# Head of the first superstep: the first three gate chunks run on centred activations, with the reciprocal deviation applied after the matmul

A Trainium2 kernel in raw Bass for eight cores, reviewed for correctness before it was run.

## The reference

~~~python
import numpy as np
import jax
import jax.numpy as jnp
def _softmax(x, axis=-1):
    return jax.nn.softmax(x, axis=axis)
def _gelu(x):
    return jax.nn.gelu(x, approximate=True)
def _silu(x):
    return jax.nn.silu(x)
def _sigmoid(x):
    return jax.nn.sigmoid(x)
def _layernorm(x, axis=-1, eps=1e-5):
    m = jnp.mean(x, axis=axis, keepdims=True)
    v = jnp.var(x, axis=axis, keepdims=True)
    return (x - m) / jnp.sqrt(v + eps)
def _scatter_add(tgt, idx, src, axis=0):
    return tgt.at[idx].add(src)
def _segment_sum(src, seg, n):
    return jax.ops.segment_sum(src, seg, n)
kernel_name = 'mk_recurrent_d1_jaxref_1024_fc2cca'
def setup_inputs(seed: int = 0):
    np.random.seed(seed)
    _w = jnp.asarray
    def _L0_attn_setup():
        import jax, jax.numpy as jnp
        import numpy as np
        import math
        NUM_RFS = 1024
        DIM = 1024
        OUT_DIM = 1024
        B, S = (4, 2048)
        def _rfs(xw, ab, AB, gs):
            dot_products = jnp.einsum('...d,rd->...r', xw, ab[:, None] * gs)
            correction = (0.5 * jnp.sum(xw * xw, axis=-1))[..., None] * (ab * ab)
            return 1.0 / math.sqrt(NUM_RFS) * AB * jnp.exp(dot_products - correction)
        key = jax.random.key(seed)
        k1, k2, k3, k4 = jax.random.split(key, 4)
        x = jax.random.normal(k1, (B, S, DIM), dtype=jnp.float32) * 0.03
        input_weights = jax.random.normal(k2, (OUT_DIM, DIM), dtype=jnp.float32) * 0.03
        xis = jax.random.uniform(k3, (NUM_RFS,), dtype=jnp.float32) * 0.5
        proj_matrix = jax.random.normal(k4, (NUM_RFS, DIM), dtype=jnp.float32)
        return {'x': x, 'input_weights': input_weights, 'xis': xis, 'proj_matrix': proj_matrix}
    _L0_attn_in = _L0_attn_setup()
    def _L0_ffn_setup():
        import jax, jax.numpy as jnp
        import numpy as np
        D_IN, D_HID = (1024, 4096)
        def _ternary(key, shape):
            return jax.random.randint(key, shape, -1, 2).astype(jnp.float32)
        def _tlin(x, w, s):
            return jnp.einsum('bsi,oi->bso', x, w) * s
        key = jax.random.key(seed)
        ks = jax.random.split(key, 12)
        inv = lambda fan: 1.0 / np.sqrt(fan).astype(np.float32)
        return {'x': jax.random.normal(ks[0], (4, 2048, D_IN), dtype=jnp.float32), 'w1_w': _ternary(ks[1], (D_HID, D_IN)), 'w1_s': jax.random.uniform(ks[2], (D_HID,), dtype=jnp.float32) * inv(D_IN), 'w2_w': _ternary(ks[3], (D_HID, D_IN)), 'w2_s': jax.random.uniform(ks[4], (D_HID,), dtype=jnp.float32) * inv(D_IN), 'h1_w': _ternary(ks[5], (D_HID, D_HID)), 'h1_s': jax.random.uniform(ks[6], (D_HID,), dtype=jnp.float32) * inv(D_HID), 'h2_w': _ternary(ks[7], (D_HID, D_HID)), 'h2_s': jax.random.uniform(ks[8], (D_HID,), dtype=jnp.float32) * inv(D_HID), 'w3_w': _ternary(ks[9], (D_IN, D_HID)), 'w3_s': jax.random.uniform(ks[10], (D_IN,), dtype=jnp.float32) * inv(D_HID)}
    _L0_ffn_in = _L0_ffn_setup()
    _d = {
        "L0_attn_x": _L0_attn_in["x"],
        "L0_attn_input_weights": _L0_attn_in["input_weights"],
        "L0_attn_xis": _L0_attn_in["xis"],
        "L0_attn_proj_matrix": _L0_attn_in["proj_matrix"],
        "L0_ffn_w1_w": _L0_ffn_in["w1_w"],
        "L0_ffn_w1_s": _L0_ffn_in["w1_s"],
        "L0_ffn_w2_w": _L0_ffn_in["w2_w"],
        "L0_ffn_w2_s": _L0_ffn_in["w2_s"],
        "L0_ffn_h1_w": _L0_ffn_in["h1_w"],
        "L0_ffn_h1_s": _L0_ffn_in["h1_s"],
        "L0_ffn_h2_w": _L0_ffn_in["h2_w"],
        "L0_ffn_h2_s": _L0_ffn_in["h2_s"],
        "L0_ffn_w3_w": _L0_ffn_in["w3_w"],
        "L0_ffn_w3_s": _L0_ffn_in["w3_s"],
    }
    _x0 = _d["L0_attn_x"]
    _d["L0_attn_x"] = jax.random.normal(jax.random.fold_in(jax.random.key(seed), 1), (4, 4096, 1024), dtype=_x0.dtype)
    del _x0
    return _d
def reference(L0_attn_x, L0_attn_input_weights, L0_attn_xis, L0_attn_proj_matrix, L0_ffn_w1_w, L0_ffn_w1_s, L0_ffn_w2_w, L0_ffn_w2_s, L0_ffn_h1_w, L0_ffn_h1_s, L0_ffn_h2_w, L0_ffn_h2_s, L0_ffn_w3_w, L0_ffn_w3_s):
    def _L0_attn_ref(x, input_weights, xis, proj_matrix):
        import jax, jax.numpy as jnp
        import numpy as np
        import math
        NUM_RFS = 1024
        DIM = 1024
        OUT_DIM = 1024
        B, S = (4, 2048)
        def _rfs(xw, ab, AB, gs):
            dot_products = jnp.einsum('...d,rd->...r', xw, ab[:, None] * gs)
            correction = (0.5 * jnp.sum(xw * xw, axis=-1))[..., None] * (ab * ab)
            return 1.0 / math.sqrt(NUM_RFS) * AB * jnp.exp(dot_products - correction)
        ab = xis
        AB = jnp.exp(xis)
        weights = _rfs(input_weights, ab, AB, proj_matrix)
        feats = _rfs(x, ab, AB, proj_matrix)
        return jnp.einsum('bsr,or->bso', feats, weights)
    def _L0_ffn_ref(x, w1_w, w1_s, w2_w, w2_s, h1_w, h1_s, h2_w, h2_s, w3_w, w3_s):
        import jax, jax.numpy as jnp
        import numpy as np
        D_IN, D_HID = (1024, 4096)
        def _ternary(key, shape):
            return jax.random.randint(key, shape, -1, 2).astype(jnp.float32)
        def _tlin(x, w, s):
            return jnp.einsum('bsi,oi->bso', x, w) * s
        h = jax.nn.silu(_tlin(x, w1_w, w1_s)) * _tlin(x, w2_w, w2_s)
        h = jax.nn.gelu(_tlin(h, h1_w, h1_s), approximate=False)
        h = jax.nn.gelu(_tlin(h, h2_w, h2_s), approximate=False)
        return _tlin(h, w3_w, w3_s)
    x = L0_attn_x
    xn = _layernorm(x, axis=-1)
    s = _L0_attn_ref(xn, L0_attn_input_weights, L0_attn_xis, L0_attn_proj_matrix)
    g = _silu(_L0_ffn_ref(xn, L0_ffn_w1_w, L0_ffn_w1_s, L0_ffn_w2_w, L0_ffn_w2_s, L0_ffn_h1_w, L0_ffn_h1_s, L0_ffn_h2_w, L0_ffn_h2_s, L0_ffn_w3_w, L0_ffn_w3_s))
    x = x + s * g
    return x
~~~

## The kernel before

This version passed the check below.

Parts that the change does not touch are left out, as marked.

~~~python
import contextlib
from collections import deque
import numpy as np
import concourse.bass as bass
import concourse.mybir as mybir
from concourse.bass_utils import run_bass_kernel_spmd
F32 = mybir.dt.float32
BF16 = mybir.dt.bfloat16
AF = mybir.ActivationFunctionType
ALU = mybir.AluOpType
T = 2048
N = 512
TS = 2 * N
NS = T // TS
D = 1024
H = 4096
R = 1024
LN32 = float(np.log(np.sqrt(1024.0)))
EPS = 1e-5
PLAIN = (4, 0)
class Ctr:
    def __init__(self, nc, stack, name):
        self.sem = stack.enter_context(nc.semaphore(name))
        self.n = 0
    def inc(self, instr, k=1):
        instr.then_inc(self.sem, k)
        self.n += k
        return (self, self.n)
def build_nc():
# ... lines 30 to 33 left out
    v = nc.vector
    sc = nc.scalar
    xT = nc.dram_tensor("xT", [D, T], F32, kind="ExternalInput").ap()
    projT = nc.dram_tensor("projT", [D, R], F32, kind="ExternalInput").ap()
    iwT = nc.dram_tensor("iwT", [D, R], F32, kind="ExternalInput").ap()
    w12p = nc.dram_tensor("w12p", [32, 128, 2048], F32, kind="ExternalInput").ap()
    h1p = nc.dram_tensor("h1p", [16, 4, 128, 2048], F32, kind="ExternalInput").ap()
    h2p = nc.dram_tensor("h2p", [16, 4, 128, 2048], F32, kind="ExternalInput").ap()
    w3p = nc.dram_tensor("w3p", [4, 4, 128, 2048], F32, kind="ExternalInput").ap()
    colp = nc.dram_tensor("colp", [128, 144], F32, kind="ExternalInput").ap()
    y = nc.dram_tensor("y", [D, T], F32, kind="ExternalOutput").ap()
    spill = {}
    for s_ in range(NS):
        for nm in ("h1", "h2"):
            for op in ("M3", "M6"):
                spill[s_, nm, op] = nc.dram_tensor(f"spill{s_}{nm}{op}", [128, 14, N], BF16,
                                                   kind="Internal").ap()
    xn_hbm = nc.dram_tensor("xn_hbm", [128, 16 * N], BF16, kind="Internal").ap()
    s_hbm = nc.dram_tensor("s_hbm", [128, 16, N], F32, kind="Internal").ap()
    with contextlib.ExitStack() as stack:
        E = stack.enter_context
        blk = E(nc.sbuf_tensor("blk", [128, 10, 16 * N], BF16)).ap()
        wring = E(nc.sbuf_tensor("wring", [128, 8, 2048], BF16)).ap()
        tmp = E(nc.sbuf_tensor("tmp", [128, 4, N], F32)).ap()
        stg = E(nc.sbuf_tensor("stg", [128, 4, N], BF16)).ap()
        eb = E(nc.sbuf_tensor("eb", [128, 2, N], BF16)).ap()
        cols = E(nc.sbuf_tensor("cols", [128, 144], F32)).ap()
        bias_w = E(nc.sbuf_tensor("bias_w", [128, 8], F32)).ap()
        bias_f = E(nc.sbuf_tensor("bias_f", [128, 8], F32)).ap()
        ab_neg = E(nc.sbuf_tensor("ab_neg", [128, 8], F32)).ap()
        ab_sq = E(nc.sbuf_tensor("ab_sq", [128, 8], F32)).ap()
        ones_d = E(nc.sbuf_tensor("ones_d", [128, 128], BF16)).ap()
        ones_h = E(nc.sbuf_tensor("ones_h", [128, 128], BF16)).ap()
        c_eps = E(nc.sbuf_tensor("c_eps", [128, 1], F32)).ap()
        ab_col = cols[:, 0:8]
        w1s_c = cols[:, 8:40]
        w2s_c = cols[:, 40:72]
        h1s_c = cols[:, 72:104]
        h2s_c = cols[:, 104:136]
        w3s_c = cols[:, 136:144]
        def kt(b, k):
            return blk[:, b, k * N:(k + 1) * N]
        def wide(b):
            return blk[:, b, :].rearrange("p (j c) -> p j c", j=8)
        def f32b(b):
            return blk[:, b, :].bitcast(F32).rearrange("p (j c) -> p j c", j=8)
        p = [E(nc.psum_tensor(f"pb{i}", [128, N], F32)).ap() for i in range(8)]
        cT = Ctr(nc, stack, "cT")
        cV = Ctr(nc, stack, "cV")
        cS = Ctr(nc, stack, "cS")
        cG = Ctr(nc, stack, "cG")
        d_col = Ctr(nc, stack, "d_col")
        d_x = [Ctr(nc, stack, f"d_x{i}") for i in range(8)]
        d_w = [Ctr(nc, stack, f"d_w{i}") for i in range(8)]
        d_stg = [Ctr(nc, stack, f"d_stg{i}") for i in range(4)]
        d_rel = {op: Ctr(nc, stack, f"d_rel{op}") for op in ("M3", "M6")}
        d_xn = Ctr(nc, stack, "d_xn")
        d_iw = Ctr(nc, stack, "d_iw")
        d_pj = Ctr(nc, stack, "d_pj")
        d_xf = [Ctr(nc, stack, f"d_xf{i}") for i in range(16)]
        d_y = [Ctr(nc, stack, f"d_y{i}") for i in range(8)]
        d_s = Ctr(nc, stack, "d_s")
        waited = {}
        def need(eng, *toks):
            for tok in toks:
                if tok is None:
                    continue
                ctr, val = tok
                key = (id(eng), id(ctr))
                if val <= 0 or waited.get(key, 0) >= val:
                    continue
                eng.wait_ge(ctr.sem, val)
                waited[key] = val
        def V(fn, *toks):
            need(v, (cV, cV.n), *toks)
            return cV.inc(fn())
        def S(fn, *toks):
            need(sc, (cS, cS.n), *toks)
            return cS.inc(fn())
        def G(fn, *toks):
            need(g, (cG, cG.n), *toks)
            return cG.inc(fn())
        def now(ctr):
            return (ctr, ctr.n)
        banks = deque((i, None) for i in range(8))
        def take_bank():
            i, tok = banks.popleft()
            need(t, tok)
            return i
        def free_bank(i, tok):
            banks.append((i, tok))
        def mm_group(bk, pairs, onto=False, late_ops={}):
            n = len(pairs)
            ii = None
            for i, (lhs, rhs) in enumerate(pairs):
                need(t, *late_ops.get(i, ()))
                ii = t.matmul(p[bk], lhs, rhs, start=(not onto and i == 0), stop=(i == n - 1),
                              skip_group_check=onto)
            return cT.inc(ii)
        plan = []
        for s_ in range(NS):
            for i in range(32):
                plan.append(("L", (s_, "w12", i, 0), w12p[i]))
                if i % 2 == 1 and i // 2 >= PLAIN[s_]:
                    plan.append(("S", (s_, "w12", i // 2, "sum"), None))
            for nm, src, nr in (("h1", h1p, 16), ("h2", h2p, 16), ("w3", w3p, 4)):
                for r in range(nr):
                    for q in range(4):
                        plan.append(("L", (s_, nm, r, ("a21", "a22", "a11", "a12")[q]), src[r, q]))
                    for q in ("s2", "s5", "s1"):
                        plan.append(("S", (s_, nm, r, q), None))
        plan = deque(plan)
        free_slots = deque((i, ()) for i in range(8))
        slots = {}
        def pump(most=8):
            while plan and free_slots and most:
                most -= 1
                kind, key, src = plan.popleft()
                slot, toks = free_slots.popleft()
                if kind == "L":
                    need(g, *toks)
                    toks = d_w[slot].inc(g.dma_start(wring[:, slot, :], src), 16)
                slots[key] = (slot, toks)
        def give_slot(key, *toks):
            free_slots.append((slots[key][0], toks))
            pump()
        def wtile(key, k):
            return wring[:, slots[key][0], k * 128:(k + 1) * 128]
        col_tok = d_col.inc(sy.dma_start(cols, colp), 16)
        V(lambda: v.memset(ones_d, 1.0 / D))
        V(lambda: v.memset(ones_h, 0.5))
        ones_tok = V(lambda: v.memset(c_eps, EPS))
        need(t, V(lambda: v.memset(eb[:, 0, :], 0.0)))
        V(lambda: v.tensor_scalar_add(bias_w, ab_col, -LN32), col_tok)
        V(lambda: v.tensor_scalar_mul(ab_neg, ab_col, -1.0))
        sq_tok = V(lambda: v.tensor_mul(ab_sq, ab_col, ab_col))
        cols_ready = V(lambda: v.scalar_tensor_tensor(bias_f, ab_sq, -512.0, bias_w,
                                                      op0=ALU.mult, op1=ALU.add), sq_tok)
        ln = {}
        def ln_load(s_, th, b, *toks):
            need(g, *toks)
            xb = wide(b)
            c0 = s_ * TS + th * N
            for jj in range(4):
                ln[th, "x", jj] = d_x[th * 4 + jj].inc(
                    g.dma_start(xb[:, 2 * jj:2 * jj + 2, th * N:(th + 1) * N],
                                xT[jj * 256:(jj + 1) * 256, c0:c0 + N]
                                .rearrange("(j p) c -> p j c", p=128)), 16)
        def ln_square(th, b, bq, jj, *toks):
            js, cs = slice(2 * jj, 2 * jj + 2), slice(th * N, (th + 1) * N)
            ln[th, "sq", jj] = S(lambda: sc.activation(wide(bq)[:, js, cs], wide(b)[:, js, cs],
                                                       AF.Square), ln[th, "x", jj], *toks)
        def ln_stats(th, b, bq, jj):
            xb, xq = wide(b), wide(bq)
            cs = slice(th * N, (th + 1) * N)
            if jj == 0:
                need(t, ones_tok)
                ln[th, "banks"] = (take_bank(), take_bank())
            bm, bv = ln[th, "banks"]
            need(t, ln[th, "sq", jj])
            for j in (2 * jj, 2 * jj + 1):
                t.matmul(p[bm], ones_d, xb[:, j, cs], start=(j == 0), stop=(j == 7))
                ii = t.matmul(p[bv], ones_d, xq[:, j, cs], start=(j == 0), stop=(j == 7))
            if jj == 3:
                ln[th, "q"] = cT.inc(ii)
        def ln_mean(th, f0, f1, f2):
            bm, bv = ln[th, "banks"]
            ln[th, "f"] = (f0, f1, f2)
            a = V(lambda: v.tensor_copy(f0, p[bm]), ln[th, "q"])
            free_bank(bm, a)
            ln[th, "m2"] = S(lambda: sc.activation(f1, f0, AF.Square), a)
        def ln_var(th):
            bm, bv = ln[th, "banks"]
            f0, f1, f2 = ln[th, "f"]
            c = V(lambda: v.tensor_sub(f1, p[bv], f1), ln[th, "m2"])
            free_bank(bv, c)
            ln[th, "var"] = c
        def ln_rstd(th):
            f0, f1, f2 = ln[th, "f"]
            S(lambda: sc.activation(f2, f1, AF.Ln, bias=c_eps[:, 0:1]), ln[th, "var"], ones_tok)
            ln[th, "rstd"] = S(lambda: sc.activation(f2, f2, AF.Exp, scale=-0.5))
        def ln_center(th, b, ft, jj):
            f0 = ln[th, "f"][0]
            js, cs = slice(2 * jj, 2 * jj + 2), slice(th * N, (th + 1) * N)
            V(lambda: v.tensor_sub(ft(jj), wide(b)[:, js, cs],
                                   f0.unsqueeze(1).broadcast_to([128, 2, N])))
        def ln_divide(th, bx, ft, jj):
            f2 = ln[th, "f"][2]
            js, cs = slice(2 * jj, 2 * jj + 2), slice(th * N, (th + 1) * N)
            ln[th, "xn", jj] = V(lambda: v.tensor_mul(wide(bx)[:, js, cs], ft(jj),
                                                      f2.unsqueeze(1).broadcast_to([128, 2, N])),
                                 ln[th, "rstd"])
        def ln_extra(th):
            f2 = ln[th, "f"][2]
            V(lambda: v.scalar_tensor_tensor(eb[:, th, :], f2, 512.0 * EPS, f2,
                                             op0=ALU.mult, op1=ALU.mult), ln[th, "rstd"])
        def input_sum(xnb, bl, i, xs, toks):
            xn = wide(xnb)
            b11, b12 = xn[:, 0:4, 0:N], xn[:, 0:4, N:2 * N]
            b21, b22 = xn[:, 4:8, 0:N], xn[:, 4:8, N:2 * N]
            out = blk[:, bl["out11"] if i < 4 else bl["out22"],
                      i % 4 * 2048:(i % 4 + 1) * 2048].rearrange("p (k c) -> p k c", k=4)
            xs["M2"], xs["M5"] = b11, b22
            xs[("M1", "M4", "M3", "M7", "M6")[i]] = out
            fn, x, y_ = ((v.tensor_add, b11, b22), (v.tensor_sub, b21, b11), (v.tensor_sub, b12, b22),
                         (v.tensor_add, b21, b22), (v.tensor_add, b11, b12))[i]
            toks.append(V(lambda: fn(out, x, y_)))
        def w12_weight_sums(s_, r):
            (sa, ta_), (sb, tb_) = slots[s_, "w12", 2 * r, 0], slots[s_, "w12", 2 * r + 1, 0]
            so, toks = slots[s_, "w12", r, "sum"]
            a11, a12 = wring[:, sa, 0:N], wring[:, sa, N:2 * N]
            a21, a22 = wring[:, sb, 0:N], wring[:, sb, N:2 * N]
            out = lambda i: wring[:, so, i * N:(i + 1) * N]
# ... lines 247 to 249 left out
            V(lambda: v.tensor_sub(a12, a12, a22))
            slots[s_, "w12", r, "sum"] = (so, V(lambda: v.tensor_sub(a21, a21, a11)))
        def w12_stage(s_, xnb, bl, xs, after_row, head, *toks):
            xn = wide(xnb)
            h = {"11": bl["M2"], "22": bl["M5"], "21": bl["M7"], "12": bl["M6"]}
            hv = {}
            gate_n = [0]
            def sums(i0, i1):
                rows = lambda b: blk[:, b, i0 * N:(i1 + 1) * N]
                for op, q in (("M2", "11"), ("M5", "22")):
                    ops_ready[op] = {0: [hv[q, i1 - 1]], i1: [hv[q, i1]]}
                for op, fn in (
                        ("M1", lambda: v.tensor_add(rows(bl["M1"]), rows(h["11"]), rows(h["22"]))),
                        ("M4", lambda: v.tensor_sub(rows(bl["M4"]), rows(h["21"]), rows(h["11"]))),
                        ("M3", lambda: v.tensor_sub(rows(bl["M3"]), rows(h["12"]), rows(h["22"]))),
                        ("M7", lambda: v.tensor_add(rows(h["21"]), rows(h["21"]), rows(h["22"]))),
                        ("M6", lambda: v.tensor_add(rows(h["12"]), rows(h["12"]), rows(h["11"])))):
                    if i0 == 0:
                        ops_ready[op] = {}
                    ops_ready[op][i0] = [V(fn)]
            def silu(half, row, src, tok):
                oc = half * 16 + row
                ts_ = gate_n[0] % 4
                gate_n[0] += 1
                return ts_, S(lambda: sc.activation(stg[:, ts_, :], src, AF.Silu,
                                                    scale=w1s_c[:, oc:oc + 1]),
                              tok, gate_free.get(ts_), now(d_stg[ts_]), col_tok)
            def product(q, row, ts_, a, b2, m2):
                oc = (int(q[0]) - 1) * 16 + row
                a = V(lambda: v.scalar_tensor_tensor(
                    kt(h[q], row), p[b2], w2s_c[:, oc:oc + 1], stg[:, ts_, :],
                    op0=ALU.mult, op1=ALU.mult), m2, a, *toks)
                gate_free[ts_] = a
                free_bank(b2, a)
                hv[q, row] = a
            def gate(i, th, b1, m1, b2, m2):
                row, half = i // 2, i % 2
                ts_, a = silu(half, row, p[b1], m1)
                free_bank(b1, a)
                product(str(half + 1) + str(th + 1), row, ts_, a, b2, m2)
            key = lambda i: (s_, "w12", i, 0)
            def chunk(i, th):
                cs = slice(th * N, (th + 1) * N)
                need(t, slots[key(i)][1])
                b1 = take_bank()
                m1 = mm_group(b1, [(wtile(key(i), k), xn[:, k, cs]) for k in range(8)])
                b2 = take_bank()
                m2 = mm_group(b2, [(wtile(key(i), 8 + k), xn[:, k, cs]) for k in range(8)])
                return i, th, b1, m1, b2, m2
            def head_chunks(n, th, jj, banks_):
                need(t, ln[th, "xn", jj])
                cs = slice(th * N, (th + 1) * N)
                ms = []
                for i in range(n):
                    need(t, slots[key(i)][1])
                    if jj == 0:
                        banks_.append((take_bank(), take_bank()))
                    for w in range(2):
                        for k in (2 * jj, 2 * jj + 1):
                            ii = t.matmul(p[banks_[i][w]], wtile(key(i), 8 * w + k), xn[:, k, cs],
                                          start=(k == 0), stop=(k == 7))
                        if jj == 3:
                            ms.append(cT.inc(ii))
                return [(i, th, banks_[i][0], ms[2 * i], banks_[i][1], ms[2 * i + 1])
                        for i in range(n)] if jj == 3 else None
            def row_plain(first, beside):
                ch = head(chunk, head_chunks, gate)
                for i in range(first):
                    c = ch[i] if i < len(ch) else chunk(i, 1)
                    gate(*c)
                    give_slot(key(i), c[5])
                    for w in beside.get(i, ()):
                        input_sum(xnb, bl, w, xs, xs_toks)
                    if i == 6:
                        w12_weight_sums(s_, PLAIN[s_])
                for i in range(first, 2 * PLAIN[s_]):
                    for th in range(2):
                        c = chunk(i, th)
                        gate(*c)
                    give_slot(key(i), c[5])
            def row(r):
                par = r % 2
                ta, tb = tmp[:, 2 * par, :], tmp[:, 2 * par + 1, :]
                ka, kb, ks = key(2 * r), key(2 * r + 1), (s_, "w12", r, "sum")
                def unit(bk, kw, k0, op, onto=False):
                    need(t, slots[kw][1])
                    return mm_group(bk, [(wtile(kw, k0 + k), xs[op][:, k, :]) for k in range(4)], onto)
                def plain(q):
                    kw = kb if q[0] == "2" else ka
                    cs = slice(0, N) if q[1] == "1" else slice(N, 2 * N)
                    bk = take_bank()
                    return bk, mm_group(bk, [(wtile(kw, 8 + k), xn[:, k, cs]) for k in range(8)])
                bb = take_bank()
                m = unit(bb, ks, 0, "M2")
                copy_tok = S(lambda: sc.copy(ta, p[bb]), m, t_free.get(2 * par))
                ba = take_bank()
                m = unit(ba, ks, 4, "M5")
                rr = V(lambda: v.tensor_add(ta, p[ba], ta), m, copy_tok)
                if r < 15:
                    w12_weight_sums(s_, r + 1)
                z21 = plain("21")
                bc = take_bank()
                m = unit(bc, ks, 8, "M1")
                give_slot(ks, m)
                vv = V(lambda: v.tensor_sub(ta, p[bc], ta), m, rr)
                free_bank(bc, vv)
                for i0, i1 in ((0, 3), (4, 7), (8, 11), (12, 13)):
                    if r == i1 + 1:
# ... lines 358 to 360 left out
                m = unit(bb, kb, 4, "M4", onto=True)
                g21 = silu(1, r, p[bb], m)
                z11 = plain("11")
                need(t, rr)
                m = unit(ba, ka, 0, "M3", onto=True)
                g12 = silu(0, r, p[ba], m)
                z22 = plain("22")
                product("21", r, *g21, *z21)
                after_row(r, 0)
                product("12", r, *g12, *z12)
                after_row(r, 1)
                need(t, g21[1])
                m = unit(bb, ka, 4, "M7", onto=True)
                give_slot(ka, m)
                a = V(lambda: v.tensor_add(tb, p[bb], ta), m, vv, t_free.get(2 * par + 1))
                free_bank(bb, a)
                g11 = silu(0, r, tb, a)
                t_free[2 * par + 1] = g11[1]
                need(t, g12[1])
                m = unit(ba, kb, 0, "M6", onto=True)
                give_slot(kb, m)
                a = V(lambda: v.tensor_add(ta, p[ba], ta), m)
                free_bank(ba, a)
                g22 = silu(1, r, ta, a)
                t_free[2 * par] = g22[1]
                product("11", r, *g11, *z11)
                product("22", r, *g22, *z22)
                after_row(r, 2)
            if head:
                xs, xs_toks = {}, []
                row_plain(8, {3: [0, 1], 4: [2, 3], 5: [4]})
            else:
                xs, xs_toks = xs
            need(t, *xs_toks)
            for r in range(PLAIN[s_], 16):
                row(r)
            sums(14, 15)
        gate_free = {}
        ops_ready = {}
        t_free = {}
        stg_n = [0]
        late = {}
        def weight_sums(s_, nm, r, which):
            a, b = {"s2": ("a21", "a22"), "s5": ("a11", "a12"), "s1": ("a11", "a22")}[which]
            ka, kb, ko = (s_, nm, r, a), (s_, nm, r, b), (s_, nm, r, which)
            so, toks = slots[ko]
            tok = V(lambda: v.tensor_add(wring[:, so, :], wring[:, slots[ka][0], :],
                                         wring[:, slots[kb][0], :]),
                    *toks, slots[ka][1], slots[kb][1])
# ... lines 410 to 414 left out
        def row_group(s_, nm, r, bl, nxt, emit, edge):
# ... lines 416 to 467 left out
            m = unit(ba, "a21", "M6", onto=True)
            give_slot(key("a21"), m)
            a = V(lambda: v.tensor_add(ta, p[ba], ta), m)
            free_bank(ba, a)
            t_free[2 * par] = emit("22", r, ta, a)
            if nxt:
                weight_sums(*nxt, "s1")
            edge_(6, m)
        def hidden_stage(s_, nm, bl, s_col, nxt_nm, first_tok):
# ... lines 477 to 483 left out
            def sums_out(r):
                i = 2 * (r % 2)
                a = V(lambda: v.tensor_sub(stg[:, i + 1, :], stg[:, i, :], kt(o22, r)),
                      o_tok["12", r], o_tok["22", r], now(d_stg[i + 1]))
                need(sy, a)
                d_stg[i + 1].inc(sy.dma_start(spill[s_, nm, "M3"][:, r, :], stg[:, i + 1, :]), 16)
                a = V(lambda: v.tensor_add(stg[:, i, :], stg[:, i, :], kt(o11, r)), o_tok["11", r])
                need(sy, a)
                d_stg[i].inc(sy.dma_start(spill[s_, nm, "M6"][:, r, :], stg[:, i, :]), 16)
            def sums_here(r, src):
                if r == 15:
                    fetch("M6", 2)
                    fetch("M6", 3)
                a = V(lambda: v.tensor_sub(kt(nb["M3"], r), src, kt(o22, r)),
                      o_tok["12", r], o_tok["22", r], end["u1"])
                c = V(lambda: v.tensor_add(kt(nb["M6"], r), src, kt(o11, r)), o_tok["11", r])
                gate_free[2 * (r % 2)] = c
                if r == 15:
                    ops_ready["M3"] = {0: [reload_tok["M3"]], 14: [a]}
                    ops_ready["M6"] = {0: [reload_tok["M6"]], 14: [c]}
            def emit(q, r, src, tok):
                oc = (16 if q[0] == "2" else 0) + r
                if q != "12":
                    dst = kt(bl["out" + q], r)
                    a = S(lambda: sc.activation(dst, src, AF.Gelu, scale=s_col[:, oc:oc + 1]),
                          tok, *first_tok)
                else:
                    i = 2 * (r % 2)
                    a = S(lambda: sc.activation(stg[:, i, :], src, AF.Gelu,
                                                scale=s_col[:, oc:oc + 1]),
                          tok, now(d_stg[i]), gate_free.get(i))
                o_tok[q, r] = a
                if q == "22":
                    if r < 14:
                        late[0] = [lambda: sums_out(r)]
                    else:
                        late[15 - r] = [lambda: sums_here(r, stg[:, 2 * (r % 2), :])]
                return a
            def most(b):
                return blk[:, b, 0:15 * N]
            def whole(b):
                return blk[:, b, :]
            def fetch(op, i, m=None):
                need(sy, m, *([now(d) for d in d_stg] if i == 0 else []))
                ks = slice((0, 4, 8, 11)[i], (4, 8, 11, 14)[i])
                reload_tok[op] = d_rel[op].inc(
                    sy.dma_start(blk[:, nb[op], ks.start * N:ks.stop * N].rearrange("p (k c) -> p k c", c=N),
                                 spill[s_, nm, op][:, ks, :]), 16)
            def edge_last(u, m):
                end[f"u{u}"] = m
                if 1 <= u <= 4:
                    fetch("M3", u - 1, m)
                elif u >= 5:
                    fetch("M6", u - 5, m)
                if u == 2:
                    end["s1"] = V(lambda: v.tensor_add(most(nb["M1"]), most(o11), most(o22)),
                                  m, o_tok["22", 14], o_tok["11", 14])
                elif u == 3:
                    end["s4"] = V(lambda: v.tensor_sub(most(nb["M4"]), most(o21), most(o11)),
                                  m, o_tok["21", 14])
                elif u == 6:
                    ops_ready["M2"] = {0: [o_tok["11", 14]], 15: [o_tok["11", 15]]}
                    ops_ready["M5"] = {0: [o_tok["22", 14]], 15: [o_tok["22", 15]]}
                    a = V(lambda: v.tensor_add(kt(nb["M1"], 15), kt(o11, 15), kt(o22, 15)),
                          o_tok["11", 15], o_tok["22", 15])
                    ops_ready["M1"] = {0: [end["s1"]], 15: [a]}
                    a = V(lambda: v.tensor_sub(kt(nb["M4"], 15), kt(o21, 15), kt(o11, 15)),
                          o_tok["21", 15])
                    ops_ready["M4"] = {0: [end["s4"]], 15: [a]}
                    ops_ready["M7"] = {0: [V(lambda: v.tensor_add(whole(o21), whole(o21), whole(o22)))]}
            for r in range(16):
                nxt = (s_, nm, r + 1) if r < 15 else (s_, nxt_nm, 0)
                row_group(s_, nm, r, bl, nxt, emit, edge_last if r == 15 else (lambda u, m: None))
            nb["end"] = end
            return nb
        b_x, b_q, b_xn = 7, 8, 9
        S(lambda: sc.activation(tmp[:, 0, 0:1], c_eps, AF.Ln), ones_tok)
        ln_load(0, 0, b_x)
        pump(3)
        ln_load(0, 1, b_x)
        pump()
        bl = {"M2": 0, "M5": 1, "M1": 2, "M4": 3, "M7": 4, "M3": 5, "M6": 6,
              "out11": 7, "out22": 8, "out21": 9}
        ft = [lambda jj, b=b: f32b(b)[:, 2 * jj:2 * jj + 2, :] for b in (5, 6)]
        lnf = [f32b(4)[:, i, :] for i in range(6)]
        for _ in range(24):
            t.matmul(p[7], ones_d, eb[:, 0, :], start=True, stop=True)
        for jj in range(4):
            ln_square(0, b_x, b_q, jj)
            ln_stats(0, b_x, b_q, jj)
        ln_mean(0, *lnf[0:3])
        ln_center(0, b_x, ft[0], 0)
        ln_var(0)
        ln_rstd(0)
        for jj in range(4):
            ln_square(1, b_x, b_q, jj)
        ln_center(0, b_x, ft[0], 1)
        ln_divide(0, b_xn, ft[0], 0)
        ln_divide(0, b_xn, ft[0], 1)
        def head0(chunk, head_chunks, gate):
            bk = []
            head_chunks(3, 0, 0, bk)
            ln_center(0, b_x, ft[0], 2)
            ln_divide(0, b_xn, ft[0], 2)
            head_chunks(3, 0, 1, bk)
            ln_stats(1, b_x, b_q, 0)
            ln_center(0, b_x, ft[0], 3)
            ln_divide(0, b_xn, ft[0], 3)
            head_chunks(3, 0, 2, bk)
            ln_stats(1, b_x, b_q, 1)
            ch = head_chunks(3, 0, 3, bk)
            S(lambda: sc.activation(tmp[:, 0, 0:1], c_eps, AF.Silu), ones_tok)
            ln_stats(1, b_x, b_q, 2)
            ln_stats(1, b_x, b_q, 3)
            gate(*ch[0])
            gate(*ch[1])
            ln_mean(1, *lnf[3:6])
            gate(*ch[2])
            ln_var(1)
            ln_rstd(1)
            for i in range(3, 8):
                c = chunk(i, 0)
                if i < 7:
                    ln_center(1, b_x, ft[1], i - 3)
                    ln_divide(1, b_xn, ft[1], i - 3)
                gate(*c)
            bk = []
            for jj in range(4):
                ch = head_chunks(3, 1, jj, bk)
            ln_extra(0)
            ln_extra(1)
            need(sy, ln[1, "xn", 3])
            xn_out.append(d_xn.inc(sy.dma_start(xn_hbm, blk[:, b_xn, :]), 16))
            return ch
        xn_out = []
        xn_b = b_xn
        xs_next = None
        first_toks = [[], xn_out]
        for s_ in range(NS):
            last = s_ == NS - 1
            def after_row(r, i):
                if r == 15:
                    weight_sums(s_, "h1", 0, ("s2", "s5", "s1")[i])
            w12_stage(s_, xn_b, bl, xs_next, after_row, None if s_ else head0, *first_toks[0])
            bl = hidden_stage(s_, "h1", bl, h1s_c, "h2", first_toks[1])
            end = bl.pop("end")
            bl = hidden_stage(s_, "h2", bl, h2s_c, "w3", [end["u4"], end["u5"], end["u6"]])
            end = bl.pop("end")
            fr1, fr2, fr3 = bl["out11"], bl["out22"], bl["out21"]
            w3_end = {}
            if not last:
                g_tok = {}
                fetched = {}
                def fetch_edge(u, m):
                    if u < 4:
                        j = 2 * u
                        need(g, end["u6"])
                        fetched["pj"] = d_pj.inc(
                            g.dma_start(wide(fr2)[:, j:j + 2, :], projT[j * 128:(j + 2) * 128, :]
                                        .rearrange("(j p) r -> p j r", p=128)), 16)
                    elif u == 4:
                        need(sy, end["u5"], *xn_out)
                        fetched["xn"] = d_xn.inc(sy.dma_start(blk[:, fr3, :], xn_hbm), 16)
                def emit(q, r, src, tok):
                    oc = (4 if q[0] == "2" else 0) + r
                    th = int(q[1]) - 1
                    dst = wide(fr1)[:, oc, th * N:(th + 1) * N]
                    a = S(lambda: sc.activation(dst, src, AF.Silu, scale=w3s_c[:, oc:oc + 1]),
                          tok, end["u5"])
                    g_tok[oc, th] = a
                    return a
                def edge(u, m):
                    w3_end[u] = m
                    if u == 0:
                        need(g, m)
                        w3_end["iw"] = d_iw.inc(
                            g.dma_start(wide(bl["M2"]), iwT.rearrange("(j p) r -> p j r", p=128)), 16)
                    elif u == 1:
                        ln_load(1, 0, bl["M5"], m)
                        ln_load(1, 1, bl["M5"])
                for r in range(4):
                    row_group(s_, "w3", r, bl, (s_, "w3", r + 1) if r < 3 else None, emit,
                              {1: fetch_edge, 3: edge}.get(r, lambda u, m: None))
                pj_tok, xn_tok = fetched["pj"], fetched["xn"]
                b_iw, b_x, b_sq, b_q, b_wt, b_f, b_xn1 = (
                    bl["M2"], bl["M5"], bl["M1"], bl["M4"], bl["M7"], bl["M3"], bl["M6"])
                pj = wide(fr2)
                iw, sq = wide(b_iw), wide(b_sq)
                wt = wide(b_wt)
                fv = wide(b_f)
                rot = [0]
                tf = {}
                f_tok = {}
                def expo(dst, bk, m, row, col, bias, scale, *toks):
                    i = rot[0] % 4
                    rot[0] += 1
                    a = V(lambda: v.scalar_tensor_tensor(tmp[:, i, :], row, col, p[bk],
                                                         op0=ALU.mult, op1=ALU.add),
                          m, tf.get(i), t_free.get(i))
                    free_bank(bk, a)
                    a = S(lambda: sc.activation(dst, tmp[:, i, :], AF.Exp, bias=bias, scale=scale),
                          a, cols_ready, *toks)
                    tf[i] = a
                    return a
                def feats(th, xb, *toks):
                    xn = wide(xb)
                    cs = slice(th * N, (th + 1) * N)
                    need(t, pj_tok, *toks)
                    for rc in range(8):
                        bk = take_bank()
                        m = mm_group(bk, [(pj[:, j, rc * 128:(rc + 1) * 128], xn[:, j, cs])
                                          for j in range(8)])
                        f_tok[th] = expo(fv[:, rc, cs], bk, m, eb[:, th, :], ab_col[:, rc:rc + 1],
                                         bias_f[:, rc:rc + 1], ab_col[:, rc:rc + 1], w3_end[5])
                    return m
# ... lines 699 to 814 left out
            else:
# ... lines 816 to 845 left out
                y_tok = {}
                def emit(q, r, src, tok):
                    rows, cs, oc, th = where(q, r)
                    n_ = done[0]
# ... lines 850 to 881 left out
def _pack_quads(w):
    O, I = w.shape
# ... lines 884 to 886 left out
_NC_CACHE = {}
# ... lines 888 to 920 left out
~~~

## The change

At the start of the kernel the tensor engine idles until the layer norm has produced its reciprocal standard deviation. The change copies the centred input to bf16 in a spare block and runs chunks 0 to 2 of the first token half on it. The PSUM results are multiplied by the per-token factor afterwards, which is equivalent because that factor is constant along the contraction. The normalised `xn` is still produced for chunk 3 onward, and the table-preload activations get a scratch column of their own.

~~~diff
--- before.py
+++ after.py
@@ -64,8 +64,9 @@
         ab_sq = E(nc.sbuf_tensor("ab_sq", [128, 8], F32)).ap()
         ones_d = E(nc.sbuf_tensor("ones_d", [128, 128], BF16)).ap()
         ones_h = E(nc.sbuf_tensor("ones_h", [128, 128], BF16)).ap()
         c_eps = E(nc.sbuf_tensor("c_eps", [128, 1], F32)).ap()
+        table_sc = E(nc.sbuf_tensor("table_sc", [128, 1], F32)).ap()
         ab_col = cols[:, 0:8]
         w1s_c = cols[:, 8:40]
         w2s_c = cols[:, 40:72]
         h1s_c = cols[:, 72:104]
@@ -214,10 +215,13 @@
             ln[th, "rstd"] = S(lambda: sc.activation(f2, f2, AF.Exp, scale=-0.5))
         def ln_center(th, b, ft, jj):
             f0 = ln[th, "f"][0]
             js, cs = slice(2 * jj, 2 * jj + 2), slice(th * N, (th + 1) * N)
-            V(lambda: v.tensor_sub(ft(jj), wide(b)[:, js, cs],
-                                   f0.unsqueeze(1).broadcast_to([128, 2, N])))
+            ln[th, "center", jj] = V(lambda: v.tensor_sub(
+                ft(jj), wide(b)[:, js, cs], f0.unsqueeze(1).broadcast_to([128, 2, N])))
+        def ln_centered(th, bc, ft, jj):
+            js, cs = slice(2 * jj, 2 * jj + 2), slice(th * N, (th + 1) * N)
+            ln[th, "xc", jj] = S(lambda: sc.copy(wide(bc)[:, js, cs], ft(jj)), ln[th, "center", jj])
         def ln_divide(th, bx, ft, jj):
             f2 = ln[th, "f"][2]
             js, cs = slice(2 * jj, 2 * jj + 2), slice(th * N, (th + 1) * N)
             ln[th, "xn", jj] = V(lambda: v.tensor_mul(wide(bx)[:, js, cs], ft(jj),
@@ -273,30 +277,53 @@
                 gate_n[0] += 1
                 return ts_, S(lambda: sc.activation(stg[:, ts_, :], src, AF.Silu,
                                                     scale=w1s_c[:, oc:oc + 1]),
                               tok, gate_free.get(ts_), now(d_stg[ts_]), col_tok)
-            def product(q, row, ts_, a, b2, m2):
+            def product(q, row, ts_, a, b2, m2, src=None):
                 oc = (int(q[0]) - 1) * 16 + row
                 a = V(lambda: v.scalar_tensor_tensor(
-                    kt(h[q], row), p[b2], w2s_c[:, oc:oc + 1], stg[:, ts_, :],
-                    op0=ALU.mult, op1=ALU.mult), m2, a, *toks)
+                    kt(h[q], row), p[b2] if src is None else src, w2s_c[:, oc:oc + 1],
+                    stg[:, ts_, :], op0=ALU.mult, op1=ALU.mult), m2, a, *toks)
                 gate_free[ts_] = a
-                free_bank(b2, a)
+                if src is None:
+                    free_bank(b2, a)
                 hv[q, row] = a
             def gate(i, th, b1, m1, b2, m2):
                 row, half = i // 2, i % 2
                 ts_, a = silu(half, row, p[b1], m1)
                 free_bank(b1, a)
                 product(str(half + 1) + str(th + 1), row, ts_, a, b2, m2)
             key = lambda i: (s_, "w12", i, 0)
-            def chunk(i, th):
+            def chunk(i, th, late_ops={}):
                 cs = slice(th * N, (th + 1) * N)
                 need(t, slots[key(i)][1])
                 b1 = take_bank()
-                m1 = mm_group(b1, [(wtile(key(i), k), xn[:, k, cs]) for k in range(8)])
+                m1 = mm_group(b1, [(wtile(key(i), k), xn[:, k, cs]) for k in range(8)],
+                              late_ops=late_ops)
                 b2 = take_bank()
                 m2 = mm_group(b2, [(wtile(key(i), 8 + k), xn[:, k, cs]) for k in range(8)])
                 return i, th, b1, m1, b2, m2
+            def head_centered(i, jj, banks_):
+                need(t, ln[0, "xc", jj], slots[key(i)][1])
+                if jj == 0:
+                    banks_[i] = (take_bank(), take_bank())
+                for w in range(2):
+                    for k in (2 * jj, 2 * jj + 1):
+                        ii = t.matmul(p[banks_[i][w]], wtile(key(i), 8 * w + k), wide(b_xc)[:, k, 0:N],
+                                      start=(k == 0), stop=(k == 7))
+                return cT.inc(ii)
+            def head_scale(i, banks_, m):
+                f2, k0 = ln[0, "f"][2], i % 2 * 2
+                for w in range(2):
+                    a = V(lambda: v.tensor_mul(tmp[:, k0 + w, :], p[banks_[i][w]], f2),
+                          m, ln[0, "rstd"], t_free.get(k0 + w))
+                    free_bank(banks_[i][w], a)
+                return a
+            def head_gate(i, a):
+                row, half, k0 = i // 2, i % 2, i % 2 * 2
+                ts_, a = silu(half, row, tmp[:, k0, :], a)
+                t_free[k0] = a
+                product(str(half + 1) + "1", row, ts_, a, None, a, tmp[:, k0 + 1, :])
             def head_chunks(n, th, jj, banks_):
                 need(t, ln[th, "xn", jj])
                 cs = slice(th * N, (th + 1) * N)
                 ms = []
@@ -312,9 +339,9 @@
                             ms.append(cT.inc(ii))
                 return [(i, th, banks_[i][0], ms[2 * i], banks_[i][1], ms[2 * i + 1])
                         for i in range(n)] if jj == 3 else None
             def row_plain(first, beside):
-                ch = head(chunk, head_chunks, gate)
+                ch = head(chunk, head_chunks, gate, (head_centered, head_scale, head_gate))
                 for i in range(first):
                     c = ch[i] if i < len(ch) else chunk(i, 1)
                     gate(*c)
                     give_slot(key(i), c[5])
@@ -555,10 +582,10 @@
                 nxt = (s_, nm, r + 1) if r < 15 else (s_, nxt_nm, 0)
                 row_group(s_, nm, r, bl, nxt, emit, edge_last if r == 15 else (lambda u, m: None))
             nb["end"] = end
             return nb
-        b_x, b_q, b_xn = 7, 8, 9
-        S(lambda: sc.activation(tmp[:, 0, 0:1], c_eps, AF.Ln), ones_tok)
+        b_x, b_q, b_xn, b_xc = 7, 8, 9, 2
+        S(lambda: sc.activation(table_sc, c_eps, AF.Ln), ones_tok)
         ln_load(0, 0, b_x)
         pump(3)
         ln_load(0, 1, b_x)
         pump()
@@ -572,38 +599,40 @@
             ln_square(0, b_x, b_q, jj)
             ln_stats(0, b_x, b_q, jj)
         ln_mean(0, *lnf[0:3])
         ln_center(0, b_x, ft[0], 0)
+        ln_centered(0, b_xc, ft[0], 0)
         ln_var(0)
         ln_rstd(0)
+        for jj in range(1, 4):
+            ln_center(0, b_x, ft[0], jj)
+            ln_centered(0, b_xc, ft[0], jj)
         for jj in range(4):
             ln_square(1, b_x, b_q, jj)
-        ln_center(0, b_x, ft[0], 1)
-        ln_divide(0, b_xn, ft[0], 0)
-        ln_divide(0, b_xn, ft[0], 1)
-        def head0(chunk, head_chunks, gate):
-            bk = []
-            head_chunks(3, 0, 0, bk)
-            ln_center(0, b_x, ft[0], 2)
+        def head0(chunk, head_chunks, gate, centered):
+            head_centered, head_scale, head_gate = centered
+            bk, m = {}, {}
+            for i, jj in ((0, 0), (0, 1), (1, 0), (1, 1), (0, 2), (0, 3), (1, 2), (1, 3)):
+                m[i] = head_centered(i, jj, bk)
+            ln_divide(0, b_xn, ft[0], 0)
+            ln_divide(0, b_xn, ft[0], 1)
+            a0 = head_scale(0, bk, m[0])
             ln_divide(0, b_xn, ft[0], 2)
-            head_chunks(3, 0, 1, bk)
-            ln_stats(1, b_x, b_q, 0)
-            ln_center(0, b_x, ft[0], 3)
+            a1 = head_scale(1, bk, m[1])
             ln_divide(0, b_xn, ft[0], 3)
-            head_chunks(3, 0, 2, bk)
-            ln_stats(1, b_x, b_q, 1)
-            ch = head_chunks(3, 0, 3, bk)
-            S(lambda: sc.activation(tmp[:, 0, 0:1], c_eps, AF.Silu), ones_tok)
-            ln_stats(1, b_x, b_q, 2)
-            ln_stats(1, b_x, b_q, 3)
-            gate(*ch[0])
-            gate(*ch[1])
+            for jj in range(4):
+                m[2] = head_centered(2, jj, bk)
+            S(lambda: sc.activation(table_sc, c_eps, AF.Silu), ones_tok)
+            for jj in range(4):
+                ln_stats(1, b_x, b_q, jj)
+            head_gate(0, a0)
+            head_gate(1, a1)
             ln_mean(1, *lnf[3:6])
-            gate(*ch[2])
+            head_gate(2, head_scale(2, bk, m[2]))
             ln_var(1)
             ln_rstd(1)
             for i in range(3, 8):
-                c = chunk(i, 0)
+                c = chunk(i, 0, {2 * jj: [ln[0, "xn", jj]] for jj in range(4)} if i == 3 else {})
                 if i < 7:
                     ln_center(1, b_x, ft[1], i - 3)
                     ln_divide(1, b_xn, ft[1], i - 3)
                 gate(*c)
~~~

## The check

The check is the build for the chip, then a run in the instruction-level simulator with its race detector on. The run must end, and the outputs must be finite and agree with the reference within bounds. The ways it can end:

A. it passes
B. a data race: two accesses to the same memory (SBUF, PSUM or DRAM) that nothing orders, a PSUM bank conflict among them
C. a semaphore race: a wait that different increments can meet, or an increment or clear that is not ordered with a wait and can change what the wait sees
D. deadlock or hang: instructions wait on each other for ever, whether the build finds the cycle, the simulator stops, or the run times out
E. NaN or inf turns up in an output or on the way
F. wrong values: finite, but they differ from the reference by more than the check allows
G. a read of memory that was never written or still holds another tile's data, or an access out of bounds
H. the build refuses the kernel: no space, an operand or instruction that the hardware rules do not allow, or a check of the builder such as low-precision accumulation
I. the chip stops the program with an error

## The review, before the run

**Block 2 (`b_xc`).** It is the future `M1` block and nothing uses it before the head. ScalarE writes it in `ln_centered` after `ln[th, "center", jj]`. TensorE reads it after `need(t, ln[0, "xc", jj], ...)`. Its next writer is `sums(0, 3)` on VectorE at row 4. By then VectorE has waited for `m[2]` in `head_scale(2, ...)`. That token comes from the last `head_centered` call, so every read of the block is covered. Layouts match: `wide(bc)[:, js, cs]` is written for `js` = 2jj..2jj+1, and `wide(b_xc)[:, k, 0:N]` is read for the same k.

**Block 5 (`ft[0]`).** ScalarE now reads it beside VectorE's `ln_divide`. The next writer is the `M3` sum at row 4, ordered through xc, then `m[2]`, then VectorE.

**Block 4 (`lnf`, and also the "21" results).** The f32 slices f0, f1 and f2 of half 0 cover `kt` rows 0–1, 2–3 and 4–5. `head_gate(1, a1)` writes row 0, over f0. All four centres are already issued, and ScalarE's square of f0 is covered because `ln_var` waits on `m2`. Chunks 3, 5 and 7 write rows 1, 2 and 3. `f2` in rows 4–5 stays intact for `head_scale(2)` and `ln_extra(0)`. The half-1 slices are rows 6–11 and are not touched.

**PSUM banks.** After the half-0 statistics the queue is 2..7, 0, 1.
- Chunk 0 takes 2 and 3, and chunk 1 takes 4 and 5.
- Both pairs are put back with VectorE tokens. Chunk 2 then takes 6 and 7, and the half-1 statistics take 0 and 1.
- Chunk 3 takes 2 and 3, waiting on `head_scale(0)`.

The interleaved groups each own a whole bank, so one `start` cannot clear another's bits (the Trainium skill, "PSUM — Partial Sum Buffer"). `m[0]` and `m[1]` are overwritten on each call, so they end as the tokens of the jj=3 calls, which carry `stop`. Warm-up matmuls on bank 7 precede chunk 2 on the same engine, as before.

**`tmp`.** This place deserves the least trust. Chunks 0 and 2 share slots 0 and 1; chunk 1 uses slots 2 and 3.
- ScalarE reads the even slot. `t_free[k0] = a` stores that token before `head_scale(2)` overwrites it.
- The odd slot is written and read only by VectorE, whose `V` wrapper waits for its own previous count.
- Row 4's `sc.copy(ta, ...)` and row 5's come after ScalarE's own silu read of the same slot.
- The old preload wrote `tmp[:, 0, 0:1]` and would now collide with `head_scale(0)`. It goes to `table_sc` instead.

**`stg`.** `silu` and `product` keep the rotation and `gate_free`. With `src` given, `product` skips `free_bank`, and `head_scale` has already freed both banks. There is no double free.

**`xn`.** TensorE no longer waits for half 0 early. `chunk(3, 0, {2 * jj: [ln[0, "xn", jj]] ...})` places the waits at k = 0, 2, 4, 6 of the first group, and the second group inherits them. The `xn_hbm` store waits on `ln[1, "xn", 3]`, a later VectorE count.

**Deadlock.** Every `need` names a count whose increment was emitted earlier in program order, so no cycle can form. VectorE's `head_scale(0)` waits on TensorE, which at that point waits only on the xc copies and the weight loads. Those copies depend on centres issued earlier.

**Weights.** `pump` fills eight slots with chunks 0–7. Each slot is returned only after the half-1 chunk, later on TensorE than the centred reads.

**Numerics.** `ones_d` broadcasts the statistics to all partitions, so `f2` on an output partition is the token's factor. Centred values are of order one, so the bf16 rounding matches that of `xn`. The scaling is in fp32, with one PSUM input per VectorE instruction.

**Space.** The listed tensors sum to 212,168 bytes per partition. That is below the about 208 KiB left after the descriptor scratch (the Trainium skill, "SBUF — State Buffer"), with some room for padding.

**Python.** `head0` takes four arguments and gets four. `bk` is a dict for the centred chunks and is rebound to a list for `head_chunks`. `b_xc` and `t_free` exist before the call.

Chances: A 93%, B 2.5%, C 0.5%, D 0.5%, E 0.5%, F 1%, G 0.5%, H 1%, I 0.5%.

Forecast: A

## The result

The version passed the check. It also gave the right result on a Trainium2 chip.

## An earlier try

An earlier version of this change failed with a data race:

~~~text
RaceCondition: Single-core race (core 0)
READ(blk) without proper synchronization with prior op WRITE(blk) which is DVE instruction #19, but this READ is only synchronized with DVE instructions through #17.
Prior Instruction I-230 : DVE TensorTensor out=[dt.bfloat16@blk_set+77824:[[81920, 128], [1024, 2], [1, 512]]] in=[dt.float32@blk_set+22528:[[40960, 128], [1, 1024]], dt.float32@blk_set+17408:[[40960, 128], [0, 2], [1, 512]]] op=AluOpType.mult  update:S[cV]++1
Current Instruction I-321 :  PE Matmult out=[dt.float32@pb2_set:[[512, 128], [1, 512]]] in=[dt.bfloat16@blk_set+77824:[[81920, 128], [1, 512]], dt.bfloat16@wring_set+6656:[[16384, 128], [1, 128]]] start_tensor_calc=False stop_tensor_calc=False tile_size=(128, 128) tile_position=(0, 0) 
~~~

From that version to this one:

~~~diff
--- before.py
+++ after.py
@@ -287,23 +287,24 @@
                 if src is None:
                     free_bank(b2, a)
                 hv[q, row] = a
             def gate(i, th, b1, m1, b2, m2):
                 row, half = i // 2, i % 2
                 ts_, a = silu(half, row, p[b1], m1)
                 free_bank(b1, a)
                 product(str(half + 1) + str(th + 1), row, ts_, a, b2, m2)
             key = lambda i: (s_, "w12", i, 0)
-            def chunk(i, th):
+            def chunk(i, th, late_ops={}):
                 cs = slice(th * N, (th + 1) * N)
                 need(t, slots[key(i)][1])
                 b1 = take_bank()
-                m1 = mm_group(b1, [(wtile(key(i), k), xn[:, k, cs]) for k in range(8)])
+                m1 = mm_group(b1, [(wtile(key(i), k), xn[:, k, cs]) for k in range(8)],
+                              late_ops=late_ops)
                 b2 = take_bank()
                 m2 = mm_group(b2, [(wtile(key(i), 8 + k), xn[:, k, cs]) for k in range(8)])
                 return i, th, b1, m1, b2, m2
             def head_centered(i, jj, banks_):
                 need(t, ln[0, "xc", jj], slots[key(i)][1])
                 if jj == 0:
                     banks_[i] = (take_bank(), take_bank())
                 for w in range(2):
                     for k in (2 * jj, 2 * jj + 1):
@@ -624,19 +625,19 @@
             for jj in range(4):
                 ln_stats(1, b_x, b_q, jj)
             head_gate(0, a0)
             head_gate(1, a1)
             ln_mean(1, *lnf[3:6])
             head_gate(2, head_scale(2, bk, m[2]))
             ln_var(1)
             ln_rstd(1)
             for i in range(3, 8):
-                c = chunk(i, 0)
+                c = chunk(i, 0, {2 * jj: [ln[0, "xn", jj]] for jj in range(4)} if i == 3 else {})
                 if i < 7:
                     ln_center(1, b_x, ft[1], i - 3)
                     ln_divide(1, b_xn, ft[1], i - 3)
                 gate(*c)
             bk = []
             for jj in range(4):
                 ch = head_chunks(3, 1, jj, bk)
             ln_extra(0)
             ln_extra(1)
~~~

## Why

**The normalised input read by chunk 3.** The earlier try decides this place. Before the change, half 0 of `xn` first reached TensorE through `head_chunks`, which begins with `need(t, ln[th, "xn", jj])`. The change moves chunks 0 to 2 of half 0 to `head_centered`, which waits on `ln[0, "xc", jj]`, so `chunk(3, 0)` becomes the first reader of half 0 of `xn`. On its own, `chunk` waits only for its weight slot and its two banks.

The report fits a count of the `V` calls:
- Eight run in the setup.
- Number 9 is the copy in `ln_mean(0)`, 10 is centre 0, 11 is `ln_var(0)`, and 12 to 14 are centres 1 to 3.
- Numbers 15 and 16 are divides 0 and 1, 17 and 18 are `head_scale(0)`, and 19 is divide 2.
- Numbers 20 and 21 are `head_scale(1)`, and 22 is divide 3.

Chunk 3 takes bank 2, whose token is count 17 from `head_scale(0)`. That wait happened to cover divides 0 and 1, but not divide 2.

The read at offset 77824 is block 9 (9 × 8192 = 73728) plus 4 × 1024, which is k = 4. The weight offset 6656 is slot 3, k = 4. So the reported pair is divide 2 against the fifth matmul of chunk 3's first group.

The passing version supplies `{2 * jj: [ln[0, "xn", jj]] for jj in range(4)}`. `mm_group` issues `need(t, *late_ops.get(i, ()))` before each matmul. The waits at k = 0 and k = 2 are dropped as already met. Those at k = 4 and k = 6 wait for counts 19 and 22. The second group and chunks 4 to 7 follow on the same engine.

**No cycle.** Divide 3 sits behind `head_scale(1)`, which waits for `m[1]`. TensorE issues that matmul before chunk 3, so the new waits can be met.

**Block 2.** ScalarE writes the centred copy after `ln[th, "center", jj]`, and TensorE reads it after `xc`. Its next writer is the `M1` sum. VectorE reaches that only after `head_scale(2, bk, m[2])`, and `m[2]` follows the last centred read.

**`tmp`.** `head_scale(2)` reuses slots 0 and 1 from chunk 0. For slot 0, the one ScalarE reads, `t_free[k0] = a` orders it after that read; slot 1 is written and read by VectorE alone. VectorE had also waited for that same token in chunk 0's `product`, so the order is held twice.

The table preloads moved to `table_sc`. With the `Silu` one left on `tmp[:, 0, 0:1]`, ScalarE would write a column of the slot that `head_scale(0)` fills, with no wait on that VectorE write, since its `ones_tok` is count 3 (not run).

**Banks.** Chunks 0, 1 and 2 take 2/3, 4/5 and 6/7, and the half-1 statistics take 0/1. The interleaved groups never share a bank. `product` skips `free_bank` when `src` is given, because `head_scale` has already returned the bank. `head_gate` passes `None` as `b2`, so without that test `None` would have gone into the queue (not run).

**Numerics.** `f2` does not depend on the contraction index, so scaling the PSUM result per token gives the same product up to rounding.

**Not settled.** The race report shows one unordered pair, not what the unordered read returned. No printed run shows the error margin or whether the head became faster.

## On a chip

The printed result says that this version also gave the right result on a Trainium2 chip, so for correctness the simulator pass does not stand alone here. Whether TensorE really idles less at the start is open, because no timing is shown.

## The review in hindsight

The forecast was right. The step that decided it is the `xn` paragraph: "TensorE no longer waits for half 0 early", followed by the quoted `late_ops` dictionary and "the second group inherits them". The earlier try shows that this is the wait on which the change turns. The review's bank walk, in which chunk 3 takes 2 and 3 and waits on `head_scale(0)`, is also borne out for bank 2 by `pb2_set` and "through #17" in the report.

One real flaw is the ranking. The review put the least trust in `tmp`, but the reuse of slot 0 is ordered twice, by `t_free` and by the wait in chunk 0's `product`, and slot 1 is VectorE's alone. The fragile place was chunk 3's read of `xn`. Without the added waits its first group is covered only up to count 17, through a bank token that has nothing to do with `xn`. Counting the `V` calls from 15 to 22 would have shown how narrow that cover was.

## What to carry to other kernels

When a change removes or reroutes the first consumer of a buffer, find which wait that consumer performed and check that the new first consumer performs it too; later readers on the same engine may have relied on it silently. A wait for an unrelated resource, such as a freed PSUM bank, can cover part of a buffer by chance: in the earlier try the first two pieces were covered and the third was not. Where one engine raises a semaphore in order, as here because `V` waits for its own previous count, number the producer's instructions and compare each piece's count with the highest count the reader has waited for. This comparison does not carry over to a semaphore shared by several DMAs in flight, whose increments can arrive mixed.
